# A change to a kernel

A Trainium2 kernel in Tile for eight cores. Each change is traced through the code before it is run; then its result is given, and at the end why.

## The inputs

From the reference program:

~~~python
kernel_name = 'mk_conv_preact_d2_conv_nhwc256_9b78ad'
~~~

The reference program's inputs, by name, type and shape, before any split over the cores:

~~~text
x: bfloat16 [32, 32, 64, 256]
L0_conv_z: bfloat16 [32, 256, 16]
L0_conv_W1: bfloat16 [16, 128]
L0_conv_b1: bfloat16 [128]
L0_conv_g1: bfloat16 [128]
L0_conv_be1: bfloat16 [128]
L0_conv_W2: bfloat16 [128, 12288]
L0_conv_b2: bfloat16 [12288]
L0_conv_Wb1: bfloat16 [16, 128]
L0_conv_bb1: bfloat16 [128]
L0_conv_gb1: bfloat16 [128]
L0_conv_beb1: bfloat16 [128]
L0_conv_Wb2: bfloat16 [128, 64]
L0_conv_bb2: bfloat16 [64]
L1_conv_z: bfloat16 [32, 256, 16]
L1_conv_W1: bfloat16 [16, 128]
L1_conv_b1: bfloat16 [128]
L1_conv_g1: bfloat16 [128]
L1_conv_be1: bfloat16 [128]
L1_conv_W2: bfloat16 [128, 12288]
L1_conv_b2: bfloat16 [12288]
L1_conv_Wb1: bfloat16 [16, 128]
L1_conv_bb1: bfloat16 [128]
L1_conv_gb1: bfloat16 [128]
L1_conv_beb1: bfloat16 [128]
L1_conv_Wb2: bfloat16 [128, 64]
L1_conv_bb2: bfloat16 [64]
~~~

## The kernel

This version passes the check below.

~~~python
from contextlib import ExitStack
from concourse import mybir
from concourse.libnrt import (PhysicalAddress, get_dma_mask_from_physical,
                              logical_to_physical_core_id)
from concourse.masks import make_identity
BF = mybir.dt.bfloat16
F32 = mybir.dt.float32
AF = mybir.ActivationFunctionType
ALU = mybir.AluOpType
AX = mybir.AxisListType
GROUPS = [list(range(8))]
EPS = 1e-5
NAMES = ("z", "W1", "b1", "g1", "be1", "W2", "b2", "Wb1", "bb1", "gb1", "beb1", "Wb2", "bb2")
def input_shard_spec():
    ax = ("core_a", "core_b", "hbm")
    return {"x": (None, ax, None, None),
            "L0_conv_z": (ax, None, None), "L1_conv_z": (ax, None, None)}
def kernel(tc, ins, outs):
    nc = tc.nc
    Kernel(tc, nc, ins, outs[0]).build()
class Kernel:
    def __init__(self, tc, nc, ins, out):
        self.tc, self.nc, self.ins, self.out = tc, nc, ins, out
    def use(self, eng, ns):
        self.load[eng] += ns
    def pick(self, act_ns, dve_ns):
        if self.only:
            return self.only
        e = "A" if self.load["A"] + act_ns <= self.load["D"] + dve_ns else "D"
        self.load[e] += act_ns if e == "A" else dve_ns
        return e
    def build(self):
        tc, nc = self.tc, self.nc
        self.load, self.only = {"A": 0.0, "D": 0.0}, None
        self.pid = nc.sync.partition_id()
        with ExitStack() as st:
            E = st.enter_context
            self.cp = E(tc.sbuf_pool(name="cp", bufs=1))
            self.wp = E(tc.sbuf_pool(name="wp", bufs=2))
            self.xtp = E(tc.sbuf_pool(name="xtp", bufs=2))
            self.xnp = E(tc.sbuf_pool(name="xnp", bufs=4))
            self.w2s = E(tc.sbuf_pool(name="w2s", bufs=2))
            self.w2pp = E(tc.sbuf_pool(name="w2pp", bufs=1))
            self.pp1 = E(tc.sbuf_pool(name="pp1", bufs=1))
            self.sp = E(tc.sbuf_pool(name="sp", bufs=2))
            self.pw = E(tc.psum_pool(name="pw", bufs=6))
            self.pc = E(tc.psum_pool(name="pc", bufs=1))
            self.img = [[nc.dram_tensor(f"img{b}{h}", [7, 32, 32, 256], BF, kind="Internal") for h in range(2)]
                        for b in range(2)]
            self.rows = [nc.dram_tensor(f"rows{i}", [32, 64, 256], BF, kind="Internal") for i in range(2)]
            self.btmp = [nc.dram_tensor(f"btmp{i}", [2, 4, 4, 32, 64], BF, kind="Internal") for i in range(2)]
            self.body()
    def body(self):
        tc, nc, cp = self.tc, self.nc, self.cp
        self.w2, self.par, self.wt, self.xT = {}, {}, {}, {}
        self.scale, self.nbias = {}, {}
        par0 = self.params(0)
        next(par0)
        self.idb = cp.tile([128, 128], BF, name="idb")
        make_identity(nc, self.idb[:])
        self.idf = cp.tile([128, 128], F32, name="idf")
        nc.gpsimd.tensor_copy(self.idf[:], self.idb[:])
        self.sel = cp.tile([128, 16, 128], BF, name="sel")
        for r in range(2):
            p0 = 64 * r
            for b in range(4):
                nc.gpsimd.tensor_copy(
                    self.sel[p0:p0 + 64, 4 * b:4 * b + 4].rearrange("p k (c s) -> p k c s", c=4),
                    self.idb[p0:p0 + 64, p0 + 16 * b:p0 + 16 * b + 16].rearrange("p (c k o) -> p k c o", c=4, o=1)
                    .broadcast_to([64, 4, 4, 32]))
        self.eps = cp.tile([128, 1], F32, name="eps")
        nc.vector.memset(self.eps[:], EPS)
        warm = self.sp.tile([128, 1], F32, name="warm")
        nc.scalar.activation(warm[:], self.eps[:], AF.Sqrt)
        nat = self.wp.tile([128, 64, 192], BF, name="w")
        w2 = self.ins["L0_conv_W2"][:, :].rearrange("h (i s) -> h i s", i=64)
        for k in range(2):
            nc.sync.dma_start(out=nat[:, 32 * k:32 * k + 32, :], in_=w2[:, 32 * k:32 * k + 32, :])
        list(par0)
        self.x = []
        xin = self.ins["x"]
        for b in range(4):
            t = cp.tile([128, 64, 64], BF, name=f"x{b}")
            self.x.append(t)
            for c in range(4):
                nc.sync.dma_start(out=t[32 * c:32 * c + 32], in_=xin[:, b, :, 64 * c:64 * c + 64])
        for q in range(4):
            self.w2[0, q] = self.w2pp.tile([128, 48, 64], BF, name=f"w2p{q}")
        def permute(q, h, e):
            self.copy(e, self.w2[0, q][:, :, 32 * h:32 * h + 32],
                      nat[:, 32 * h:32 * h + 32, 48 * q:48 * q + 48].rearrange("h i s -> h s i"))
        self.stats = cp.tile([128, 8, 4, 6], F32, name="st")
        h0 = list(self.hidden(0))
        g0, g1, xs = list(self.wgen(0)), list(self.wgen(1)), list(self.x_stats())
        E = mybir.EngineType
        with tc.manual_schedule(engines={E.PE, E.Activation, E.DVE}):
            self.mix(h0[:5])
            permute(0, 0, "A")
            permute(0, 1, "D")
            permute(1, 0, "A")
            for q in range(1, 4):
                permute(q, 1, "D")
            permute(2, 0, "D")
            permute(3, 0, "D")
            self.only = "A"
            self.mix(g0[:20], xs[:8])
            self.mix(h0[5:7], g0[20:24])
            self.mix(g0[24:36], xs[8:16])
            self.mix(h0[7:8], g0[36:38])
            self.mix(g0[38:], xs[16:24])
            self.mix(h0[8:9], g1[:2])
            self.mix(xs[24:], g1[2:10])
            self.norm_pre(0)
            self.mix(g1[10:16], h0[9:])
            self.only = None
            self.load = {"A": 0.0, "D": 0.0}
            self.norm_post(0)
            self.mix(self.make_xT(0, 0, True))
        list(self.params(1))
        h1 = list(self.hidden(1))
        for l in range(2):
            n = 4 * l
            last = l == 1
            self.mix(self.conv(n), self.make_xT(l, 1), g1[16:] if l == 0 else [])
            if last:
                self.own(0)
                self.send(0)
                self.mix(g1[8:], self.make_xT(l, 2))
                self.mix(self.wgen(6), self.conv(5))
                self.own(1)
                self.send(1)
                self.mix(self.wgen(7), self.conv(6), self.make_xT(l, 3))
                self.own(2)
                land = self.wp.tile([128, 3, 2, 4096], BF, name="w")
                self.relay(land, [(2, 0), (2, 1), (2, 2)])
                self.mix(self.conv(7))
                land2 = self.wp.tile([128, 3, 2, 4096], BF, name="w")
                self.relay(land2, [(2, 3), (3, 0), (3, 1)], 3)
                self.relay(land, [(3, 2), (3, 3)])
            else:
                self.mix(self.wgen(2), self.conv(1), self.make_xT(l, 2), h1)
                self.mix(self.with_w2(self.wgen(3)), self.conv(2), self.make_xT(l, 3))
                self.mix(self.wgen(4), self.conv(3))
                g1 = list(self.wgen(5))
                with tc.manual_schedule(engines={E.PE, E.Activation, E.DVE}):
                    self.norm_pre(1)
                    self.only = "A"
                    self.mix(g1[:8])
                    self.only = None
                    self.norm_post(1)
                    self.mix(self.make_xT(1, 0, True))
    def mix(self, *gens):
        items = [list(g) for g in gens]
        n = [len(i) for i in items]
        pos = [0] * len(items)
        while any(p < m for p, m in zip(pos, n)):
            k = min((j for j in range(len(items)) if pos[j] < n[j]), key=lambda j: (pos[j] + 0.5) / n[j])
            items[k][pos[k]]()
            pos[k] += 1
    def with_w2(self, gen):
        items = list(gen)
        per = len(items) // 4
        self.w2_load_next(0)
        self.w2_load_next(1)
        for i, f in enumerate(items):
            yield f
            if (i + 1) % per == 0:
                yield (lambda q=(i + 1) // per - 1: self.w2_next(q))
    def w2_load_next(self, q):
        w2 = self.ins["L1_conv_W2"][:, :].rearrange("h (i s) -> h i s", i=64)
        t = self.w2s.tile([128, 64, 48], BF, name="w2s")
        self.nc.sync.dma_start(out=t[:], in_=w2[:, :, 48 * q:48 * q + 48])
        self.w2["nat", q] = t
    def w2_next(self, q):
        t = self.w2["nat", q]
        self.w2[1, q] = self.w2pp.tile([128, 48, 64], BF, name=f"w2p{q}")
        self.nc.gpsimd.tensor_copy(self.w2[1, q][:], t[:].rearrange("h i s -> h s i"))
        if q < 2:
            self.w2_load_next(q + 2)
    def copy(self, eng, out, in_):
        nc = self.nc
        if eng == "A":
            nc.scalar.activation(out, in_, AF.Copy)
        elif eng == "D":
            nc.vector.tensor_copy(out, in_)
        else:
            nc.gpsimd.tensor_copy(out, in_)
    def params(self, l):
        nc, cp, p1 = self.nc, self.cp, self.pp1
        g = lambda n: self.ins[f"L{l}_conv_{n}"]
        q = nc.scalar if l == 0 else nc.sync
        z = p1.tile([128, 8, 17], BF, name=f"z{l}")
        w1 = p1.tile([17, 256], BF, name=f"w1{l}")
        gb = p1.tile([128, 4], BF, name=f"gb{l}")
        gf = p1.tile([128, 4], F32, name=f"gf{l}")
        b2 = p1.tile([128, 192], BF, name="b2")
        b2r = cp.tile([128, 3, 64], BF, name=f"b2r{l}")
        wb2 = p1.tile([128, 64], BF, name=f"wb2{l}")
        bb2 = p1.tile([128, 64], BF, name=f"bb2{l}")
        nc.vector.memset(z[:, :, 16:17], 1.0)
        row = lambda n: g(n)[:].rearrange("(o n) -> o n", o=1)
        col = lambda n: g(n)[:].rearrange("(n o) -> n o", o=1)
        nc.sync.dma_start(out=z[:, :, 0:16], in_=g("z")[:, :, :].rearrange("b l a -> (b l) a").rearrange("(p k) a -> p k a", p=128))
        q.dma_start(out=w1[0:16, 0:128], in_=g("W1")[:, :])
        q.dma_start(out=w1[16:17, 0:128], in_=row("b1"))
        q.dma_start(out=gb[:, 0:1], in_=col("g1"))
        q.dma_start(out=gb[:, 1:2], in_=col("be1"))
        yield
        nc.gpsimd.dma_start(out=w1[0:16, 128:256], in_=g("Wb1")[:, :])
        nc.gpsimd.dma_start(out=w1[16:17, 128:256], in_=row("bb1"))
        nc.gpsimd.dma_start(out=gb[:, 2:3], in_=col("gb1"))
        nc.gpsimd.dma_start(out=gb[:, 3:4], in_=col("beb1"))
        for r in range(2):
            nc.gpsimd.dma_start(out=b2[64 * r:64 * r + 64], in_=g("b2")[:].rearrange("(i s) -> i s", i=64))
        nc.gpsimd.dma_start(out=wb2[:], in_=g("Wb2")[:, :])
        nc.gpsimd.dma_start(out=bb2[:], in_=row("bb2").broadcast_to([128, 64]))
        for j in range(2):
            nc.gpsimd.tensor_copy(gf[:, 2 * j:2 * j + 2], gb[:, 2 * j:2 * j + 2])
        for k in range(3):
            nc.gpsimd.tensor_copy(b2r[:, 2 - k, :], b2[:, k:192:3])
        self.par[l] = dict(z=z, w1=w1, gf=gf, b2r=b2r, wb2=wb2, bb2=bb2)
    def hidden(self, l):
        nc, cp, sp, p1 = self.nc, self.cp, self.sp, self.pp1
        P = self.par[l]
        zT = self.w2s.tile([17, 8, 128], BF, name="w2s")
        hT = [cp.tile([128, 128, 8], BF, name=f"hT{l}"), self.w2s.tile([128, 128, 8], BF, name="w2s")]
        P["hT"] = hT[0][:].rearrange("p n k -> p (n k)").rearrange("p (b c t) -> p b c t", b=4, c=4)
        hb = hT[1][:].rearrange("p n k -> p (n k)").rearrange("p (m n) -> p m n", m=8)
        held = {}
        def trans():
            pz = self.pw.tile([128, 8, 128], BF, name="pw")
            for k in range(8):
                nc.tensor.transpose(pz[0:17, k, :], P["z"][:, k, :], self.idb[:])
            nc.vector.tensor_copy(zT[:], pz[0:17])
        def first(j, e):
            ph = self.pw.tile([128, 4, 128], F32, name="pw")
            mv = sp.tile([128, 4, 2], F32, name="mv")
            rstd = sp.tile([128, 4], F32, name="rstd")
            s6 = sp.tile([128, 4, 6], F32, name="s6")
            for k in range(4):
                nc.tensor.matmul(ph[:, k, :], zT[:, 4 * e + k, :], P["w1"][:, 128 * j:128 * j + 128], start=True, stop=True)
            for k in range(4):
                nc.vector.bn_stats(s6[:, k, :], ph[:, k, :])
            for k in range(4):
                nc.vector.bn_aggr(mv[:, k, :], s6[:, k, :])
            nc.scalar.activation(rstd[:], mv[:, :, 1], AF.Sqrt, bias=self.eps[:])
            held[j, e] = ph, mv, rstd
            self.use("D", 1100)
        def second(j, e):
            ph, mv, rstd = held[j, e]
            nc.vector.reciprocal(rstd[:], rstd[:])
            hn = sp.tile([128, 4, 128], BF, name="hn")
            pt = self.pw.tile([128, 4, 128], BF, name="pw")
            for k in range(4):
                nc.vector.tensor_scalar(hn[:, k, :], ph[:, k, :], mv[:, k, 0:1], rstd[:, k:k + 1], ALU.subtract, ALU.mult)
                nc.tensor.transpose(pt[:, k, :], hn[:, k, :], self.idb[:])
            nc.scalar.activation(hT[j][:, :, 4 * e:4 * e + 4].rearrange("p n k -> p k n"), pt[:], AF.Relu,
                                 scale=P["gf"][:, 2 * j:2 * j + 1], bias=P["gf"][:, 2 * j + 1:2 * j + 2])
            self.use("D", 1700)
            self.use("A", 660)
        def bias():
            pb = self.pw.tile([128, 512], F32, name="pw")
            for kk in range(8):
                nc.tensor.matmul(pb[:, 64 * kk:64 * kk + 64], hb[:, kk, :], P["wb2"][:], start=True, stop=True)
            bs = self.w2s.tile([128, 8, 64], BF, name="w2s")
            nc.vector.tensor_tensor(bs[:], pb[:].rearrange("p (k o) -> p k o", k=8),
                                    P["bb2"][:].rearrange("p (k o) -> p k o", k=1).broadcast_to([128, 8, 64]), ALU.add)
            for ch in range(2):
                for r in range(2):
                    p0 = 64 * ch + 32 * r
                    for b in range(4):
                        nc.sync.dma_start(out=self.btmp[l][r, b, ch::2].rearrange("c p o -> p c o"),
                                          in_=bs[p0:p0 + 32, 2 * b:2 * b + 2, :])
            bm = cp.tile([128, 512], BF, name=f"bm{l}")
            nc.sync.dma_start(out=bm[:], in_=self.btmp[l][:, :, :, :, :].rearrange("r b c p o -> (r b c p o)")
                              .rearrange("(n f) -> n f", f=512))
            P["bm"] = bm
        yield trans
        for j in range(2):
            for e in range(2):
                yield (lambda j=j, e=e: first(j, e))
            for e in range(2):
                yield (lambda j=j, e=e: second(j, e))
        yield bias
    def wgen(self, n):
        nc = self.nc
        l, b = divmod(n, 4)
        P = self.par[l]
        def group(o0, k):
            if o0 == 0 and k == 0:
                self.wt[n] = self.wp.tile([128, 128, 3, 64], BF, name="w")
            ps = self.pw.tile([128, 4, 128], F32, name="pw")
            wq = self.w2[l, o0 // 16]
            for s in range(4):
                sl = 3 * (o0 % 16 + s) + k
                for r in range(2):
                    nc.tensor.matmul(ps[64 * r:64 * r + 64, s, :], wq[:, sl, :],
                                     P["hT"][:, b, :, 32 * r:32 * r + 32],
                                     start=True, stop=True, skip_group_check=True)
            self.copy(self.pick(478, 602), self.wt[n][:, :, k, o0:o0 + 4].rearrange("p q o -> p o q"), ps[:])
        for o0 in range(0, 64, 4):
            for k in range(3):
                yield (lambda o0=o0, k=k: group(o0, k))
    def conv(self, n):
        nc = self.nc
        l, b = divmod(n, 4)
        P = self.par[l]
        st = {}
        def taps(j):
            return max(j - 1, 0), min(j + 1, 7)
        def shared(blk):
            xT = self.xT[l, b]
            ps = st["ps"] = [self.pc.tile([128, 512], F32, name=f"pc{r}") for r in range(2)]
            b2 = P["b2r"][:].rearrange("p k o -> p (k o)")
            for r in range(2):
                p0 = 64 * r
                nc.tensor.matmul(ps[r][:], self.sel[p0:p0 + 64, 4 * b + blk, :], P["bm"][p0:p0 + 64, :], start=True, stop=False,
                                 tile_position=(p0, 0), skip_group_check=True)
            for j in range(-1, 9):
                lo, hi = taps(j)
                k0 = 1 - j + lo
                for r in range(2):
                    p0 = 64 * r
                    nc.tensor.matmul(ps[r][:, 64 * lo:64 * hi + 64], xT[p0:p0 + 64, 8 * blk + j + 1, :],
                                     b2[p0:p0 + 64, 64 * k0:64 * (k0 + hi - lo + 1)], start=False, stop=False,
                                     tile_position=(p0, 0), skip_group_check=True)
        def own(blk, part):
            xT = self.xT[l, b]
            ps = st["ps"]
            wv = self.wt[n][:].rearrange("p q k o -> p (q k o)")
            q0 = 8 * blk
            for j in (range(-1, 4), range(4, 9))[part]:
                lo, hi = taps(j)
                m = hi - lo + 1
                for c in range(4):
                    for r in range(2):
                        p0 = 64 * r
                        if not 0 <= 64 * c + 32 * r + q0 + j < 256:
                            continue
                        off = (32 * c + q0 + lo) * 192 + (j - lo + 1) * 64
                        if off + 128 * m <= 24576:
                            rhs = wv[p0:p0 + 64, off:off + 128 * m].rearrange("p (m o) -> p m o", m=m)[:, :, 0:64]
                        else:
                            rhs = wv[p0:p0 + 64, off - 64:off - 64 + 128 * m].rearrange("p (m o) -> p m o", m=m)[:, :, 64:128]
                        nc.tensor.matmul(ps[r][32 * c:32 * c + 32, 64 * lo:64 * hi + 64],
                                         xT[p0:p0 + 64, q0 + j + 1, 32 * c:32 * c + 32], rhs, start=False, stop=False,
                                         tile_position=(p0, 32 * c), skip_group_check=True)
            if part == 1:
                for r in range(2):
                    t0 = 32 * r + q0
                    xs = self.x[b][:, :, t0:t0 + 8]
                    nc.vector.tensor_tensor(xs, ps[r][:].rearrange("p (v o) -> p o v", v=8), xs, ALU.add)
                    self.use("D", 602)
                if l == 0:
                    for r in range(2):
                        t0 = 32 * r + q0
                        nc.vector.bn_stats(self.stats[:, t0 // 8, b, :], self.x[b][:, :, t0:t0 + 8])
                        self.use("D", 602)
        for blk in range(4):
            yield (lambda blk=blk: (shared(blk), own(blk, 0)))
            yield (lambda blk=blk: own(blk, 1))
    def x_stats(self):
        def one(b, g):
            self.nc.vector.bn_stats(self.stats[:, g, b, :], self.x[b][:, :, 8 * g:8 * g + 8])
            self.use("D", 602)
        for b in range(4):
            for g in range(8):
                yield (lambda b=b, g=g: one(b, g))
    def norm_pre(self, l):
        tc, nc, cp, sp = self.tc, self.nc, self.cp, self.sp
        mv = sp.tile([128, 8, 2], F32, name="gmv")
        for g in range(8):
            nc.vector.bn_aggr(mv[:, g, :], self.stats[:, g].rearrange("p b s -> p (b s)"))
        sm = sp.tile([128, 16], F32, name="gsm")
        nc.vector.tensor_tensor(sm[:, 8:16], mv[:, :, 0], mv[:, :, 0], ALU.mult)
        nc.vector.tensor_tensor(sm[:, 8:16], sm[:, 8:16], mv[:, :, 1], ALU.add)
        nc.vector.tensor_copy(sm[:, 0:8], mv[:, :, 0])
        pt = self.pw.tile([128, 512], F32, name="pw")
        nc.tensor.transpose(pt[0:16, 0:128], sm[:], self.idf[:])
        mine = cp.tile([16, 4], F32, name=f"mine{l}")
        nc.vector.tensor_reduce(mine[:], pt[0:16, 0:128].rearrange("p (c s) -> p c s", c=4), AX.X, ALU.add)
        self.every = cp.tile([16, 8, 4], F32, name=f"every{l}")
        with tc.collective(replica_groups=GROUPS, shared_outs=[self.every[:]], sems=1) as cc:
            (recv,) = cc.sems
            cc.remote_dma_broadcast_einops(self.every[:], mine[:], remote_sem=recv, repeat="R p f -> S p R f")
            cc.wait_inc(recv, 16, acquire=[self.every[:]])
    def norm_post(self, l):
        nc, cp, sp = self.nc, self.cp, self.sp
        red = sp.tile([16, 4], F32, name="gred")
        nc.vector.tensor_reduce(red[:], self.every[:].rearrange("p r c -> p c r"), AX.X, ALU.add)
        rx = self.pp1.tile([16, 4, 32], F32, name="grx")
        nc.vector.tensor_copy(rx[:], red[:].rearrange("p (c o) -> p c o", o=1).broadcast_to([16, 4, 32]))
        pa = self.pw.tile([128, 512], F32, name="pw")
        nc.tensor.matmul(pa[:, 0:16], rx[:].rearrange("p c s -> p (c s)"), self.idf[0:16, 0:16], start=True, stop=True)
        s = sp.tile([128, 16], F32, name="gs")
        nc.vector.tensor_scalar(s[:], pa[:, 0:16], 1.0 / 256, None, ALU.mult)
        v = sp.tile([128, 8], F32, name="gv")
        nc.vector.tensor_tensor(v[:], s[:, 0:8], s[:, 0:8], ALU.mult)
        nc.vector.tensor_tensor(v[:], s[:, 8:16], v[:], ALU.subtract)
        nc.vector.tensor_scalar(v[:], v[:], 0.0, None, ALU.max)
        sc = cp.tile([128, 8], F32, name=f"gsc{l}")
        nb = cp.tile([128, 8], F32, name=f"gnb{l}")
        nc.scalar.activation(sc[:], v[:], AF.Sqrt, bias=self.eps[:])
        nc.vector.reciprocal(sc[:], sc[:])
        nc.vector.scalar_tensor_tensor(nb[:], s[:, 0:8], -1.0, sc[:], ALU.mult, ALU.mult)
        self.scale[l], self.nbias[l] = sc, nb
    def make_xT(self, l, b, fast=False):
        nc = self.nc
        sc, nb = self.scale[l], self.nbias[l]
        def halo(xn, t, dst):
            xT = self.xT[l, b]
            ph = self.pw.tile([128, 128], BF, name="pw")
            for r in range(2):
                nc.tensor.transpose(ph[64 * r:64 * r + 64, :], xn[:, t, 1 - r, :], self.idb[:])
            if dst == 0:
                nc.vector.tensor_copy(xT[0:64, 0, 32:128], ph[0:64, 0:96])
                nc.vector.tensor_copy(xT[64:128, 0, :], ph[64:128, :])
                nc.vector.memset(xT[0:64, 0, 0:32], 0.0)
            else:
                nc.vector.tensor_copy(xT[64:128, 33, 0:96], ph[64:128, 32:128])
                nc.vector.tensor_copy(xT[0:64, 33, :], ph[0:64, :])
                nc.vector.memset(xT[64:128, 33, 96:128], 0.0)
        held = {}
        def scaled(tg):
            if tg == 0:
                self.xT[l, b] = self.xtp.tile([128, 34, 128], BF, name="xT")
            xn = held[tg] = self.xnp.tile([128, 8, 2, 64], BF, name="xn")
            for r in range(2):
                g = 4 * r + tg
                src = self.x[b][:, :, 8 * g:8 * g + 8].rearrange("p i t -> p t i")
                e = "DADADADD"[2 * tg + r] if fast else "D"
                self.use(e, 456 if e == "D" else 710)
                if e == "A":
                    nc.scalar.activation(xn[:, :, r, :], src, AF.Identity, bias=nb[:, g:g + 1], scale=sc[:, g:g + 1])
                else:
                    nc.vector.tensor_scalar(xn[:, :, r, :], src, sc[:, g:g + 1], nb[:, g:g + 1], ALU.mult, ALU.add)
        def turned(tg):
            xn = held[tg]
            pt = self.pw.tile([128, 8, 128], BF, name="pw")
            for t in range(8):
                nc.tensor.transpose(pt[:, t, :], xn[:, t].rearrange("p r i -> p (r i)"), self.idb[:])
            self.copy("ADAA"[tg] if fast else self.pick(904, 602), self.xT[l, b][:, 1 + 8 * tg:9 + 8 * tg, :], pt[:])
        if fast:
            yield (lambda: [scaled(tg) for tg in range(4)])
            yield (lambda: [turned(tg) for tg in range(4)])
            yield (lambda: halo(held[3], 7, 0))
            yield (lambda: halo(held[0], 0, 33))
        else:
            for tg in range(4):
                yield (lambda tg=tg: scaled(tg))
                yield (lambda tg=tg: (turned(tg), halo(held[0], 0, 33) if tg == 0 else halo(held[3], 7, 0) if tg == 3 else None))
    def routes(self, cc):
        for arm in self.tc.SwitchCoreId([mybir.EngineType.Pool], n=128):
            rank = arm.logical % 8
            base = arm.logical - rank
            dst = logical_to_physical_core_id(base, arm.node_id_4, trn_type="TRN2")
            pa = PhysicalAddress.from_phys(dst, node_id=arm.node_id_4)
            to = dict(remote_sem=cc.sems[0], pid=pa.pnc, routing_id=pa.rid,
                      dma_engine_mask=get_dma_mask_from_physical(int(arm) % 128, dst))
            incs = 0
            for k in range(1, 8):
                src = logical_to_physical_core_id(base + k, arm.node_id_4, trn_type="TRN2")
                incs += bin(get_dma_mask_from_physical(src, dst)).count("1")
            yield rank, to, incs
    def own(self, b):
        with self.tc.If(self.pid == 0) as first:
            for c in range(4):
                self.nc.sync.dma_start(out=self.out[:, b, :, 64 * c:64 * c + 64], in_=self.x[b][32 * c:32 * c + 32])
        if b < 2:
            return
        with first.Else():
            for c in range(4):
                self.nc.sync.dma_start(out=self.rows[b - 2][:, :, 64 * c:64 * c + 64], in_=self.x[b][32 * c:32 * c + 32])
    def send(self, b):
        tc, nc = self.tc, self.nc
        img = self.img[b]
        with tc.collective(replica_groups=GROUPS, shared_outs=[i[:, :, :, :] for i in img], sems=2, stream=f"img{b}") as cc:
            for rank, to, incs in self.routes(cc):
                if rank == 0:
                    cc.wait_entry_barrier(synchronizes=[])
                for h in range(2):
                    to["remote_sem"] = cc.sems[h]
                    for c in range(4 if rank else 0):
                        cc.remote_dma(img[h][rank - 1, :, :, 64 * c:64 * c + 64],
                                      self.x[b][32 * c:32 * c + 32, 32 * h:32 * h + 32, :], **to)
                    if rank == 0:
                        cc.wait_inc(cc.sems[h], 4 * incs, acquire=[img[h][:, :, :, :]])
        for h in range(2):
            with tc.If(self.pid == 0):
                for k in range(1, 8):
                    nc.sync.dma_start(out=self.out[:, 4 * k + b, 32 * h:32 * h + 32, :], in_=img[h][k - 1])
    def relay(self, land, parts, own=None):
        tc, nc = self.tc, self.nc
        if own is not None:
            self.own(own)
        with tc.collective(replica_groups=GROUPS, shared_outs=[land[:, k] for k in range(len(parts))], sems=len(parts),
                           stream="land", alternate_barrier_sems=True) as cc:
            for rank, to, incs in self.routes(cc):
                p0 = 32 * (rank % 4)
                if rank == 0:
                    cc.wait_entry_barrier(synchronizes=[])
                for k, (b, q) in enumerate(parts):
                    to["remote_sem"] = cc.sems[k]
                    if rank:
                        cc.remote_dma(land[p0:p0 + 32, k, rank // 4, :],
                                      self.rows[b - 2][:, 16 * q:16 * q + 16, :].rearrange("s o l -> s (o l)"), **to)
                    else:
                        cc.wait_inc(cc.sems[k], incs, acquire=[land[:, k]])
        for k, (b, q) in enumerate(parts):
            with tc.If(self.pid == 0):
                for r in range(1, 8):
                    p0 = 32 * (r % 4)
                    nc.sync.dma_start(out=self.out[:, 4 * r + b, 16 * q:16 * q + 16, :].rearrange("s o l -> s (o l)"),
                                      in_=land[p0:p0 + 32, k, r // 4, :])
~~~

## The check

Each version is built for the chip and then run in the instruction-level simulator with its race detector on. The run must end, and the outputs must be finite and agree with the reference within bounds. A version can fail by a data race, a semaphore race, a deadlock, NaN or inf, wrong values, a read of memory that it has not written, or a refusal by the build. The simulator fills memory that was never written with NaN and refuses most reads of bytes that still belong to an earlier tile. Tile gives a tile its slot at its first write; tiles of one tag take their slots in the order in which the code first writes them, while other ready work may be reordered; a deadlock over slots is found when the kernel is built.

## Change 1, to the kernel above

~~~diff
--- before.py
+++ after.py
@@ -98,20 +98,19 @@
             permute(0, 0, "A")
             permute(0, 1, "D")
             permute(1, 0, "A")
+            self.mix(h0[5:7])
             for q in range(1, 4):
                 permute(q, 1, "D")
-            permute(2, 0, "D")
+            permute(2, 0, "A")
             permute(3, 0, "D")
             self.only = "A"
-            self.mix(g0[:20], xs[:8])
-            self.mix(h0[5:7], g0[20:24])
-            self.mix(g0[24:36], xs[8:16])
-            self.mix(h0[7:8], g0[36:38])
-            self.mix(g0[38:], xs[16:24])
-            self.mix(h0[8:9], g1[:2])
-            self.mix(xs[24:], g1[2:10])
+            self.mix(g0[:6])
+            self.mix(h0[7:9])
+            self.mix(g0[6:36], xs[:16])
+            self.mix(g0[36:], xs[16:24])
+            self.mix(g1[:8], xs[24:])
             self.norm_pre(0)
-            self.mix(g1[10:16], h0[9:])
+            self.mix(g1[8:16], h0[9:])
             self.only = None
             self.load = {"A": 0.0, "D": 0.0}
             self.norm_post(0)
@@ -121,31 +120,34 @@
         for l in range(2):
             n = 4 * l
             last = l == 1
-            self.mix(self.conv(n), self.make_xT(l, 1), g1[16:] if l == 0 else [])
             if last:
+                self.mix(self.conv(n, True))
                 self.own(0)
                 self.send(0)
-                self.mix(g1[8:], self.make_xT(l, 2))
-                self.mix(self.wgen(6), self.conv(5))
+                self.mix(g1, self.make_xT(l, 1))
+                self.mix(self.conv(5, True), self.make_xT(l, 2))
                 self.own(1)
                 self.send(1)
+                self.mix(self.wgen(6))
                 self.mix(self.wgen(7), self.conv(6), self.make_xT(l, 3))
                 self.own(2)
                 land = self.wp.tile([128, 3, 2, 4096], BF, name="w")
                 self.relay(land, [(2, 0), (2, 1), (2, 2)])
-                self.mix(self.conv(7))
+                self.mix(self.conv(7, True))
                 land2 = self.wp.tile([128, 3, 2, 4096], BF, name="w")
                 self.relay(land2, [(2, 3), (3, 0), (3, 1)], 3)
                 self.relay(land, [(3, 2), (3, 3)])
             else:
+                self.mix(self.conv(n), self.make_xT(l, 1), g1[16:])
                 self.mix(self.wgen(2), self.conv(1), self.make_xT(l, 2), h1)
                 self.mix(self.with_w2(self.wgen(3)), self.conv(2), self.make_xT(l, 3))
-                self.mix(self.wgen(4), self.conv(3))
+                g4 = list(self.wgen(4))
+                self.mix(g4[:38], self.conv(3))
                 g1 = list(self.wgen(5))
                 with tc.manual_schedule(engines={E.PE, E.Activation, E.DVE}):
                     self.norm_pre(1)
                     self.only = "A"
-                    self.mix(g1[:8])
+                    self.mix(g4[38:])
                     self.only = None
                     self.norm_post(1)
                     self.mix(self.make_xT(1, 0, True))
@@ -198,6 +200,7 @@
         wb2 = p1.tile([128, 64], BF, name=f"wb2{l}")
         bb2 = p1.tile([128, 64], BF, name=f"bb2{l}")
         nc.vector.memset(z[:, :, 16:17], 1.0)
+        self.par[l] = dict(z=z, w1=w1, gf=gf, gb=gb)
         row = lambda n: g(n)[:].rearrange("(o n) -> o n", o=1)
         col = lambda n: g(n)[:].rearrange("(n o) -> n o", o=1)
         nc.sync.dma_start(out=z[:, :, 0:16], in_=g("z")[:, :, :].rearrange("b l a -> (b l) a").rearrange("(p k) a -> p k a", p=128))
@@ -205,20 +208,18 @@
         q.dma_start(out=w1[16:17, 0:128], in_=row("b1"))
         q.dma_start(out=gb[:, 0:1], in_=col("g1"))
         q.dma_start(out=gb[:, 1:2], in_=col("be1"))
+        q.dma_start(out=w1[0:16, 128:256], in_=g("Wb1")[:, :])
+        q.dma_start(out=w1[16:17, 128:256], in_=row("bb1"))
+        q.dma_start(out=gb[:, 2:3], in_=col("gb1"))
+        q.dma_start(out=gb[:, 3:4], in_=col("beb1"))
         yield
-        nc.gpsimd.dma_start(out=w1[0:16, 128:256], in_=g("Wb1")[:, :])
-        nc.gpsimd.dma_start(out=w1[16:17, 128:256], in_=row("bb1"))
-        nc.gpsimd.dma_start(out=gb[:, 2:3], in_=col("gb1"))
-        nc.gpsimd.dma_start(out=gb[:, 3:4], in_=col("beb1"))
         for r in range(2):
             nc.gpsimd.dma_start(out=b2[64 * r:64 * r + 64], in_=g("b2")[:].rearrange("(i s) -> i s", i=64))
         nc.gpsimd.dma_start(out=wb2[:], in_=g("Wb2")[:, :])
         nc.gpsimd.dma_start(out=bb2[:], in_=row("bb2").broadcast_to([128, 64]))
-        for j in range(2):
-            nc.gpsimd.tensor_copy(gf[:, 2 * j:2 * j + 2], gb[:, 2 * j:2 * j + 2])
         for k in range(3):
             nc.gpsimd.tensor_copy(b2r[:, 2 - k, :], b2[:, k:192:3])
-        self.par[l] = dict(z=z, w1=w1, gf=gf, b2r=b2r, wb2=wb2, bb2=bb2)
+        self.par[l].update(b2r=b2r, wb2=wb2, bb2=bb2)
     def hidden(self, l):
         nc, cp, sp, p1 = self.nc, self.cp, self.sp, self.pp1
         P = self.par[l]
@@ -232,6 +233,7 @@
             for k in range(8):
                 nc.tensor.transpose(pz[0:17, k, :], P["z"][:, k, :], self.idb[:])
             nc.vector.tensor_copy(zT[:], pz[0:17])
+            nc.vector.tensor_copy(P["gf"][:], P["gb"][:])
         def first(j, e):
             ph = self.pw.tile([128, 4, 128], F32, name="pw")
             mv = sp.tile([128, 4, 2], F32, name="mv")
@@ -301,7 +303,7 @@
         for o0 in range(0, 64, 4):
             for k in range(3):
                 yield (lambda o0=o0, k=k: group(o0, k))
-    def conv(self, n):
+    def conv(self, n, alone=False):
         nc = self.nc
         l, b = divmod(n, 4)
         P = self.par[l]
@@ -310,7 +312,10 @@
             return max(j - 1, 0), min(j + 1, 7)
         def shared(blk):
             xT = self.xT[l, b]
-            ps = st["ps"] = [self.pc.tile([128, 512], F32, name=f"pc{r}") for r in range(2)]
+            if alone and blk % 2:
+                ps = st[blk] = [self.pw.tile([128, 512], F32, name="pw") for r in range(2)]
+            else:
+                ps = st[blk] = [self.pc.tile([128, 512], F32, name=f"pc{r}") for r in range(2)]
             b2 = P["b2r"][:].rearrange("p k o -> p (k o)")
             for r in range(2):
                 p0 = 64 * r
@@ -326,7 +331,7 @@
                                      tile_position=(p0, 0), skip_group_check=True)
         def own(blk, part):
             xT = self.xT[l, b]
-            ps = st["ps"]
+            ps = st[blk]
             wv = self.wt[n][:].rearrange("p q k o -> p (q k o)")
             q0 = 8 * blk
             for j in (range(-1, 4), range(4, 9))[part]:
@@ -400,8 +405,7 @@
         nc.vector.tensor_scalar(v[:], v[:], 0.0, None, ALU.max)
         sc = cp.tile([128, 8], F32, name=f"gsc{l}")
         nb = cp.tile([128, 8], F32, name=f"gnb{l}")
-        nc.scalar.activation(sc[:], v[:], AF.Sqrt, bias=self.eps[:])
-        nc.vector.reciprocal(sc[:], sc[:])
+        nc.gpsimd.tensor_scalar(sc[:], v[:], EPS, -0.5, ALU.add, ALU.pow)
         nc.vector.scalar_tensor_tensor(nb[:], s[:, 0:8], -1.0, sc[:], ALU.mult, ALU.mult)
         self.scale[l], self.nbias[l] = sc, nb
     def make_xT(self, l, b, fast=False):
~~~

### Trace

1. Inventory, in diff order.
 - `body`, manual block: `h0[5:7]` moves ahead of the last permutes; `permute(2, 0)` moves to ScalarE; g0, h0, xs and g1 are re-sliced. Touches, among others, tags `pw`, `mv`, `rstd`, `s6`, `hn`, `w` and `w2s`.
 - Loop over l: layer 1 runs `conv(4, True)` alone, then all of wgen(5) with make_xT(1,1), then `conv(5, True)` with make_xT(1,2), then wgen(6). wgen(4) is split at 38. Touches tags `w`, `xT`, `xn`, `pw`, `pc0` and `pc1`.
 - `params`: the four bias-branch DMAs move to `q` ahead of `yield`; `self.par[l]` is set early; the gf copies leave GpSimd.
 - `hidden.trans`: one VectorE copy, gb to gf, [128,4].
 - `conv`: with `alone`, odd blocks use two `pw` banks; `st` is keyed by blk.
 - `norm_post`: ScalarE Sqrt plus VectorE reciprocal become one GpSimd `tensor_scalar` with add and pow.

2. Coverage of the lists. h0 has 10 items: trans, first(0,0), first(0,1), second(0,0), second(0,1), first(1,0), first(1,1), second(1,0), second(1,1), bias. The slices [:5], [5:7], [7:9], [9:] cover each once, in order. g0 has 16·3 = 48: [:6], [6:36], [36:]. xs has 32: [:16], [16:24], [24:], all before `norm_pre(0)`. g1 of wgen(1): [:8], [8:16], then [16:] in the l=0 branch. g4: [:38] and [38:]. The later g1, wgen(5), is emitted whole. Nothing is dropped or doubled.

3. Names and bytes in `params`. Is a key read before it exists? `next(par0)` reaches the yield after `self.par[l] = dict(z=z, w1=w1, gf=gf, gb=gb)`. `list(par0)` then runs `.update(b2r=b2r, wb2=wb2, bb2=bb2)` on the same dict, before `list(self.hidden(0))`. Closures read `P["wb2"]` later still. gb columns 0 to 3 are each written by a DMA before trans is emitted, and w1 columns 128:256 have both `w1[0:16, ...]` and `w1[16:17, ...]`. `nc.vector.tensor_copy(P["gf"][:], P["gb"][:])` converts bf16 to fp32 in SBUF. The first reader of gf is second(0,0), four items or fewer later. For l=1, `list(self.params(1))` precedes h1. Every byte has an earlier writer.

4. Manual order: can PE, ScalarE and VectorE wait in a ring? Emitted after h0[:5]: permutes (0,0) A, (0,1) D, (1,0) A; first(1,0) and first(1,1); permutes q,1 on D; (2,0) A; (3,0) D; g0[:6]; second(1,0) and second(1,1). first needs zT and w1. g0[:6] uses o0 of 0 and 4, so `w2[0,0]`, whose two halves are already emitted. second needs ph, mv and rstd from earlier items. Each instruction depends only on earlier emissions.

5. Slots in that order. The two ph tiles are held across g0[:6], leaving 4 of 6 `pw` banks. Each group's bank is released by its own ScalarE copy, which waits on nothing later. If slots rotated strictly, the fifth group would want a held bank. But the starting version holds its two ph tiles across `g0[24:36]`, 12 groups, so strict rotation would already have blocked it; allocation is from a free pool. After second(1,0) and (1,1) no ph is held. `mv`, `rstd` and `s6` have 2 slots: first(1,0) takes over from first(0,0), whose `mv` and `rstd` have their last reader in second(0,0). `w2s` first writes stay in the order zT, hT1, bs; bs takes zT's slot, whose readers ended with first(1,1).

6. `w` slots: nat, wt0, wt1, wt2, ... over 2 buffers. wt1 (g1[:8]) needs nat's eight permutes, all emitted. wt4 needs conv(2) ended; g4[:38] runs beside conv(3), which reads wt3. g4[38:] completes wt4 before conv(4). wt5 takes wt3's slot, after conv(3). wt6 takes wt4's: conv(4) is emitted before. wt7 takes wt5's: conv(5) is emitted before wgen(7). land takes wt6's after conv(6), land2 wt7's after conv(7). No tile waits on a later reader.

7. `xT` slots, 2. xT(1,1) is now written after conv(4); its slot last held xT(0,3), read by conv(3). xT(1,2) takes xT(1,0)'s, read by conv(4). xT(1,3) takes xT(1,1)'s, read by conv(5). conv(5) comes after make_xT(1,1) completes. Its inputs are x[1] from layer 0, which conv(5) updates only later.

8. `alone` in conv. Blocks 0 and 2 use pc0 and pc1; blocks 1 and 3 use two `pw` tiles of 512·4 = 2048 bytes, one bank each. Does `own(blk, part)` find the right one? `ps = st[blk]`, set by `shared(blk)` one item earlier. The two row tiles keep separate banks: `ps[0]` only from p0=0, `ps[1]` only from p0=64. The Trainium skill states that different row tiles may not write one bank at once, and that condition remains satisfied. The first matmul has start=True over 128 partitions × 512 columns, so the later ones accumulate on this bank's own bits, whatever wgen or a transpose left. A reused bank waits for its previous reader.

9. Could those held banks starve make_xT(1,2)? Between shared(1) and own(1,1) at most a turned and a halo tile come in; four banks remain, and each is emptied by copies that do not depend on conv. wgen(5)'s tiles precede conv(5)'s in code order. conv(4) and conv(7) run alone. No ring forms. For conv(n) at l=0 alone is False, so only pc is used.

10. `nc.gpsimd.tensor_scalar(sc[:], v[:], EPS, -0.5, ALU.add, ALU.pow)`. Operands are SBUF fp32 [128,8], so GpSimd's ban on PSUM is not touched. v is clamped at 0 by `ALU.max`, so the base is at least 1e-5 and the result finite, equal to 1/sqrt(v+eps). Pow on this engine is something the Trainium skill does not say; no printed line rejects it. v comes from VectorE and sc goes to VectorE, ordinary cross-engine edges for which Tile emits waits. On Pool it follows the collective whose data it depends on; `wait_inc(recv, 16, ...)` needs nothing after it. `self.eps` still feeds `first` and `warm`.

11. Second manual block: norm_pre(1), g4[38:], norm_post(1), make_xT(1, 0, True). No wait points forward.

12. Collectives: `send`, `relay` and `own` keep their order, waits and counts. x[0] is final after conv(4) and x[1] after conv(5) when sent, and no later code writes them. SBUF gains no tile.

13. Weighing. No fault was found on any traced path. The riskiest new access is the pair of `pw` banks in the odd blocks, closed by `st[blk]` and the per-row-tile allocation; the riskiest operand is pow on GpSimd, unsettled but computing the right value. The forecast is a pass.

Verdict before the run: it passes the check (chance of passing: 88 in 100).

### Result

The version was refused by the build.

~~~text
AssertionError: tensor_scalar on nc.gpsimd: op0=add and op1=pow must each be one of bypass, add, subtract, mult, max, min, is_equal, is_gt, is_ge, is_le, is_lt, the Pool engine's TENSOR_SCALAR op set (neuron-cc: NCC_IXCG966 "Instruction engine check failed (Pool)"; a bit-vector op pair is a Vector-engine-only form there, NCC_IBIR766). not_equal and the bit-vector ops run on nc.vector.tensor_scalar; divide, pow, mod and abs_max on neither engine's tensor_scalar
~~~

## Trying a fix

The build refuses `nc.gpsimd.tensor_scalar(sc[:], v[:], EPS, -0.5, ALU.add, ALU.pow)` in `norm_post`: the message names op0=add and op1=pow, and pow is outside the listed Pool set. It adds that pow, like divide, is on neither engine's `tensor_scalar`, so moving the line to `nc.vector` would be refused too. The change set this off by replacing the ScalarE `Sqrt` and the VectorE `reciprocal`. Step 10 took the operation as unsettled and judged only its value and operands. A repair has to supply 1/sqrt(v + eps) in `sc` from accepted operations, before `nb` reads it. `Sqrt` with `bias=self.eps[:]`, then `reciprocal`, does so and is already accepted in `hidden`. This is the only printed `ALU.pow`, and all other parts of the change stay.

~~~diff
--- before.py
+++ after.py
@@ -406,5 +406,6 @@
         sc = cp.tile([128, 8], F32, name=f"gsc{l}")
         nb = cp.tile([128, 8], F32, name=f"gnb{l}")
-        nc.gpsimd.tensor_scalar(sc[:], v[:], EPS, -0.5, ALU.add, ALU.pow)
+        nc.scalar.activation(sc[:], v[:], AF.Sqrt, bias=self.eps[:])
+        nc.vector.reciprocal(sc[:], sc[:])
         nc.vector.scalar_tensor_tensor(nb[:], s[:, 0:8], -1.0, sc[:], ALU.mult, ALU.mult)
         self.scale[l], self.nbias[l] = sc, nb
~~~

Both restored instructions passed in this same function, and the one call that the message refuses is gone. In the manual blocks ScalarE's `Sqrt` waits only for `v`, which comes from earlier VectorE work, and `reciprocal` follows it, so no ring arises. No tile or semaphore is added. The remaining risk is a fault that the refusal hid, in the re-sliced lists or the `pw` pairs of the odd blocks; their slot orders hold on a recount, which favours a pass. Chance of passing: 88 in 100.

The patched version passed the check.

The run confirms that the build accepts the pair and that no other fault met the check; it was not run on a chip. The patch cures the fault and gives up the root's move to GpSimd. One phrase needs correction. The cause says that step 10 "judged only its value and operands"; step 10 also weighed the "ordinary cross-engine edges".

## Why change 1 failed

The deciding rule comes from the message: each ALU op of a `tensor_scalar` on `nc.gpsimd` must be in the op set that the message lists. The assertion fires while the kernel is being built and tests op0 and op1 against that set; no shape, dtype, order or value enters into it. Before the change `norm_post` took the root with a ScalarE activation and inverted it on VectorE, so no Pool op set applied.

On a chip. The build refuses this version, so no program exists and nothing reaches a chip.

The trace in hindsight. Step 10 reached the right line and passed it. It checked memory (SBUF), dtype, the clamped base and the cross-engine edges. It also wrote "no printed line rejects it" and treated that silence as permission. Whether Pool's `tensor_scalar` accepts `ALU.pow` was assumed.

The printed code held a warning, though not the rule. GpSimd's compute in the first kernel is `tensor_copy`, apart from whatever `make_identity` emits, and no line there uses `ALU.pow` on any engine. Step 13 called the operand "unsettled" yet ranked the `pw` banks as the riskiest access, and the verdict put the chance at 88 in 100. The patched version keeps those banks and passes.

Step 11 also slips: it says that g4[38:] needs `w2[1,2]` and `w2[1,3]`. Item 38 has o0 = 48, so `o0 // 16` is 3 for all ten groups and only `w2[1,3]` is read. The same step does not name the source of the stats; each of conv(0) to conv(3) writes its own `b` of `self.stats`, and `norm_pre(1)` reads all four. Step 8 says that `shared(blk)` sets `st[blk]` one item earlier; that holds for part 1 only, since `shared(blk)` and `own(blk, 0)` are one item. Step 10 names VectorE alone as the engine that `sc` goes to, but the fast `make_xT` also passes it as `scale` to `nc.scalar.activation`. None of these slips bears on the refusal.

To carry over. When a change moves arithmetic to `nc.gpsimd.tensor_scalar`, check each ALU op against that engine's accepted set; here `add` is in it and `pow` is not. An op that no passing line uses on that engine stays an open risk until something shown accepts it.
